# A change to a kernel

A Trainium2 kernel in raw Bass. Each change is traced through the code before it is run; then its result is given, and at the end why.

## The inputs

The reference program's inputs, by name, type and shape:

~~~text
x: float32 [16, 512, 512]
ctx_768: float32 [16, 512, 384]
L0_xattn_W_text: float32 [512, 512]
L0_xattn_b_text: float32 [512]
L0_xattn_W_audio: float32 [384, 512]
L0_xattn_b_audio: float32 [512]
L0_xattn_W_out: float32 [512, 512]
L0_xattn_b_out: float32 [512]
L0_xattn_g1: float32 [512]
L0_xattn_beta1: float32 [512]
L0_xattn_g2: float32 [512]
L0_xattn_beta2: float32 [512]
L0_xattn_g_out: float32 [512]
L0_xattn_beta_out: float32 [512]
~~~

## The kernel

This version passes the check below. Parts that the changes do not touch are left out, as marked.

~~~python
import concourse.bass as bass
from concourse import mybir
from contextlib import ExitStack
def cross_attention(nc, x_rows, x_cols, ctx_rows, ctx_cols, w_text, b_text, b_text_col, w_audio, w_audio_t, b_audio, b_audio_col,
                    w_out, b_out, g1, beta1, g2, beta2, g_out, beta_out, out):
    f32 = mybir.dt.float32
    f32r = mybir.dt.float32r
    ALU = mybir.AluOpType
    ACT = mybir.ActivationFunctionType
    AX = mybir.AxisListType
    P = 128
    BATCHES, _, ROWS_H = x_rows.shape
    H = w_out.shape[1]
    D = w_audio.shape[0]
    T = ROWS_H // H
    L = T * P
    KH = H // P
    KD = D // P
    assert T == 4 and KH == 4 and L == 512
    SCALE = float(H) ** -0.5
    EPS = 1e-5
    DMA = 16
    def done(b, per_batch, i):
        return b * per_batch + (i + 1)
    ctx = ExitStack()
    with ctx:
        def sb(name, shape, dt=f32):
            return ctx.enter_context(nc.sbuf_tensor(name, shape, dt))
        def sem(name):
            return ctx.enter_context(nc.semaphore(name))
# ... lines 31 to 34 left out
        go_row, be_row = sb("go_row", [P, H]), sb("be_row", [P, H])
        cols = sb("cols", [P, 6, KH])
        G1, BETA1, G2, BETA2, BA, BT = range(6)
        bias_cols = sb("bias_cols", [P, 2, KH])
        ident = sb("ident", [P, P])
# ... lines 40 to 42 left out
        MINUS_HALF, EPSILON, ZERO, ONE = range(4)
# ... lines 44 to 51 left out
        work = sb("work", [P, T, L])
        squares = sb("squares", [P, KH, L])
        diag_hi, diag_lo = sb("diag_hi", [P, T, P], f32r), sb("diag_lo", [P, T, P], f32r)
        qT_hi, qT_lo = sb("qT_hi", [P, KH, L], f32r), sb("qT_lo", [P, KH, L], f32r)
        kT_hi, kT_lo = sb("kT_hi", [P, KH, L], f32r), sb("kT_lo", [P, KH, L], f32r)
        pT_hi, pT_lo = sb("pT_hi", [P, T, L], f32r), sb("pT_lo", [P, T, L], f32r)
# ... lines 58 to 63 left out
        bank = [ctx.enter_context(nc.psum_tensor(f"bank{i}", [P, 512], f32)) for i in range(8)]
        A, B = bank[0:4], bank[4:8]
        wt_in, wa_in = q_raw, k_raw[:, 0:KD, :]
        wo_in, waT_in = work[:, :, :], c_in[:, :, :]
        ba_cols = y[:, :, 0:P]
        ba_row, bt_row = squares[:, 0, :], squares[:, 1, :]
        s_wt = [sem(f"wt_landed{c}") for c in range(KH)]
        s_wa = [sem(f"wa_landed{c}") for c in range(KD)]
# ... lines 72 to 75 left out
        s_ones, s_same = sem("ones_made"), sem("same_of_32_made")
        s_cols = sem("cols_landed")
        s_const = sem("constants_made")
        s_ident0 = sem("identity_cleared")
        s_wmean = sem("weight_means")
        s_bcent = sem("biases_centred")
        s_wthi, s_wtlo = sem("wt_hi_made"), sem("wt_lo_made")
        s_wahi, s_walo = sem("wa_hi_made"), sem("wa_lo_made")
        s_bacols = sem("ba_cols_made")
        s_wvmm, s_resmm = sem("wv_product"), sem("res_product")
        s_wvhi, s_wvlo, s_res = sem("wv_hi_made"), sem("wv_lo_made"), sem("res_row_made")
        s_xTin, s_cTin, s_cin, s_xin = sem("xT_landed"), sem("cT_landed"), sem("c_landed"), sem("x_landed")
        s_xThi, s_xTlo = sem("xT_hi_made"), sem("xT_lo_made")
        s_cThi, s_cTlo = sem("cT_hi_made"), sem("cT_lo_made")
        s_chi, s_clo = sem("c_hi_made"), sem("c_lo_made")
# ... lines 91 to 113 left out
        audio = Side("audio", cT_in, cT_hi, cT_lo, wa_hi, wa_lo, KD, k_raw, kT_hi, kT_lo, 0, G2, BETA2)
        text = Side("text", xT_in, xT_hi, xT_lo, wt_hi, wt_lo, KH, q_raw, qT_hi, qT_lo, 1, G1, BETA1)
        s_smm, s_smax, s_sbias, s_exp = (
            sem("scores_product"), sem("scores_max"), sem("scores_bias"), sem("exp_made"))
        s_pinv = sem("p_inv_made")
        s_ptr, s_phi, s_plo = sem("pT_in_psum"), sem("pT_hi_made"), sem("pT_lo_made")
        s_pcmm, s_pchi, s_pclo = sem("p_ctx_product"), sem("pcT_hi_made"), sem("pcT_lo_made")
        s_omm, s_y, s_ybn, s_ymv = (
            sem("output_product"), sem("y_summed"), sem("y_bn_stats"), sem("y_mean_var"))
        s_yvar, s_yrs, s_ymr, s_ybias = sem("y_var_made"), sem("y_rstd_made"), sem("y_mr_made"), sem("y_bias_made")
        s_yn, s_yg, s_yout = sem("y_normed"), sem("y_scaled"), sem("y_finished")
        s_stored = sem("out_stored")
        block = ctx.enter_context(nc.Block())
        @block.sync
        def _(sp):
            def load_xT(b):
                sp.dma_start(xT_in[:, :, :], x_cols[b, :, :]
                             .rearrange("p (c l) -> p c l", c=KH)).then_inc(s_xTin, DMA)
            def load_cT(b):
                sp.dma_start(cT_in[:, :, :], ctx_cols[b, :, :]
                             .rearrange("p (c l) -> p c l", c=KD)).then_inc(s_cTin, DMA)
            def load_c(b):
                sp.dma_start(c_in[:, :, :], ctx_rows[b, :, :]
                             .rearrange("p (t d) -> p t d", t=T)).then_inc(s_cin, DMA)
            def load_x(b):
                sp.dma_start(y[:, :, :], x_rows[b, :, :]
                             .rearrange("p (t h) -> p t h", t=T)).then_inc(s_xin, DMA)
            for inp, src, w, w_src, landed, w_landed, chunks in (
                    (cT_in, ctx_cols, wa_in, w_audio, s_cT0, s_wa, KD),
                    (xT_in, x_cols, wt_in, w_text, s_xT0, s_wt, KH)):
                for c in range(chunks):
                    sp.dma_start(w[:, c, :], w_src[c * P:(c + 1) * P, :]).then_inc(w_landed[c], DMA)
                    sp.dma_start(inp[:, c, :], src[0, :, c * L:(c + 1) * L]).then_inc(landed[c], DMA)
            sp.wait_ge(s_cTlo, KD)
            load_cT(1)
            sp.wait_ge(s_xTlo, KH)
            load_xT(1)
            sp.wait_ge(s_wvmm, KD)
            load_c(0)
            sp.wait_ge(s_resmm, 1)
            load_x(0)
            def step(b, next1=True, next2=True):
                if next2:
                    sp.wait_ge(s_xTlo, done(b + 1, KH, KH - 1))
                    load_xT(b + 2)
                    sp.wait_ge(s_cTlo, done(b + 1, KD, KD - 1))
                    load_cT(b + 2)
                if next1:
                    sp.wait_ge(s_clo, done(b, T, T - 1))
                    load_c(b + 1)
                if not next1:
                    for t in range(T):
                        sp.wait_ge(s_yout, done(b, T, t))
                        sp.dma_start(out[b, :, t * H:(t + 1) * H], y[:, t, :]).then_inc(s_stored, DMA)
                    return
                sp.wait_ge(s_yout, done(b, T, T - 1))
                sp.dma_start(out[b, :, :].rearrange("p (t h) -> p t h", t=T), y[:, :, :]).then_inc(s_stored, DMA)
                sp.wait_ge(s_stored, DMA * (b + 1))
                load_x(b + 1)
            step(0)
            with sp.Fori(1, BATCHES - 2) as b:
                step(b)
            step(BATCHES - 2, next2=False)
            step(BATCHES - 1, next1=False, next2=False)
            sp.wait_ge(s_stored, DMA * (BATCHES - 1 + T))
        @block.tensor
        def _(pe):
            def product(psum, pairs, chunks, before_chunk=lambda k: None, after_chunk=lambda k: None):
                for k in range(chunks):
                    before_chunk(k)
# ... lines 184 to 194 left out
            def tile_product(t, left_hi, left_lo, right_hi, right_lo, chunks, psum, before_chunk=lambda k: None):
                return product(psum, halves(t, left_hi, left_lo, right_hi, right_lo), chunks, before_chunk)
# ... lines 197 to 224 left out
            def project_text(b, c, after_chunk=lambda k: None):
                pe.wait_ge(s_xTlo, done(b, KH, KH - 1))
                pe.wait_ge(audio.biased, done(b, KH, c))
                project(text, c, after_chunk)
            def sum_partitions(side, b, bank, last_reader):
                pe.wait_ge(*last_reader)
                pe.wait_ge(side.fold_made, done(b, 2, 1))
                nc.tensor.matmul(bank[:, 0:L // 32], same_of_32[:, :], side.folded[:, :], start=True,
                                 stop=True).then_inc(side.summed, 1)
            def spread(side, b, bank):
                pe.wait_ge(side.diag_made, done(b, 2, 1))
                for diag in (diag_hi, diag_lo):
                    last = nc.tensor.matmul(bank[:, :], ones[:, :], diag[:, :, :].rearrange("p t i -> p (t i)"),
                                            start=(diag is diag_hi), stop=(diag is diag_lo))
                last.then_inc(side.spread, 1)
            def scores(b):
                pe.wait_ge(text.lo_made, done(b, KH, 0))
                def chunk(k):
                    pe.wait_ge(audio.lo_made, done(b, KH, k))
                    if k:
                        pe.wait_ge(text.lo_made, done(b, KH, k))
                for t in range(T):
                    tile_product(t, qT_hi, qT_lo, kT_hi, kT_lo, KH, A[t][:, :],
                                 chunk if t == 0 else lambda k: None).then_inc(s_smm, 1)
            def probs_t(b):
                pe.wait_ge(s_exp, done(b, T, T - 1))
                for j in range(T):
                    for t in range(T):
                        last = nc.tensor.transpose(A[j][:, t * P:(t + 1) * P], work[:, t, j * P:(j + 1) * P],
                                                   ident[:, :])
                    last.then_inc(s_ptr, 1)
            def probs_ctx(b, i, after_chunk=lambda k: None):
                pe.wait_ge(s_clo, done(b, T, T - 1))
                pe.wait_ge(s_plo, done(b, T, T - 1))
                d = slice(i * P, (i + 1) * P)
                ch, cl = (lambda j: c_hi[:, j, d]), (lambda j: c_lo[:, j, d])
                ph, pl = (lambda j: pT_hi[:, j, :]), (lambda j: pT_lo[:, j, :])
                product(A[i][:, :], [(ch, ph), (cl, ph), (ch, pl)], T, after_chunk=after_chunk).then_inc(s_pcmm, 1)
            def output(b, tiles, next1=True):
                def chunk(k):
                    pe.wait_ge(s_pclo, done(b, KD, k))
                for t in tiles:
                    if next1:
                        pe.wait_ge(text.biased, done(b + 1, KH, t))
                    else:
                        pe.wait_ge(s_y, done(b - 1, T, t))
                    tile_product(t, pcT_hi, pcT_lo, wv_hi, wv_lo, KD, B[t][:, :],
                                 chunk if t == 0 else lambda k: None).then_inc(s_omm, 1)
            project_as_cut(audio, B, s_cThi, s_cTlo, s_wahi, s_walo)
            project_as_cut(text, A, s_xThi, s_xTlo, s_wthi, s_wtlo)
            pe.wait_ge(s_waT, DMA)
            pe.wait_ge(s_wo, DMA)
            for i in range(KD):
                pe.wait_ge(audio.biased, i + 1)
                for k in range(KH):
                    last = nc.tensor.matmul(B[i][:, :], waT_in[:, k, i * P:(i + 1) * P], wo_in[:, k, :],
                                            start=(k == 0), stop=(k == KH - 1))
                last.then_inc(s_wvmm, 1)
                if i == 0:
                    sum_partitions(audio, 0, B[3], (audio.biased, KH))
                elif i == 1:
                    pe.wait_ge(s_ones, 1)
                    spread(audio, 0, B[3])
            sum_partitions(text, 0, A[3], (text.biased, KH))
            pe.wait_ge(audio.normed, KH)
            pe.wait_ge(s_bacols, 1)
            for k in range(KH):
                last = nc.tensor.matmul(B[3][:, :], ba_cols[:, k, 0:P], wo_in[:, k, :],
                                        start=(k == 0), stop=(k == KH - 1))
            last.then_inc(s_resmm, 1)
            spread(text, 0, A[3])
            pe.wait_ge(s_const, 5)
            def step(b, first=False, next1=True):
                scores(b)
                if next1:
                    project_audio(b + 1, reused=not first)
                probs_t(b)
                if not next1:
                    for i in range(KD):
                        probs_ctx(b, i)
                    output(b, range(T), next1=False)
                    return
                project_text(b + 1, 0)
                project_text(b + 1, 1)
                sum_partitions(audio, b + 1, A[3], (s_plo, done(b, T, T - 1)))
                project_text(b + 1, 2)
                project_text(b + 1, 3, lambda k: k == 0 and spread(audio, b + 1, A[3]))
                probs_ctx(b, 0)
                probs_ctx(b, 1, lambda k: k == 2 and sum_partitions(
                    text, b + 1, A[3], (audio.normed, done(b + 1, KH, KH - 1))))
                probs_ctx(b, 2)
                spread(text, b + 1, A[3])
                output(b, range(T))
            step(0, first=True)
            with pe.Fori(1, BATCHES - 1) as b:
                step(b)
            step(BATCHES - 1, next1=False)
        @block.scalar
        def _(act):
            def cut_xT(b, chunks):
                if 0 in chunks:
                    act.wait_ge(s_xTin, DMA * b)
                for c in chunks:
                    nc.scalar.activation(xT_hi[:, c, :], xT_in[:, c, :], ACT.Copy).then_inc(s_xThi, 1)
# ... lines 329 to 339 left out
            def cut_c(b):
                act.wait_ge(s_cin, DMA * (b + 1))
                for t in range(T):
                    nc.scalar.activation(c_hi[:, t, :], c_in[:, t, :], ACT.Copy).then_inc(s_chi, 1)
            def square(side, b, chunks):
                if side is text and 0 in chunks:
                    act.wait_ge(audio.fold_made, done(b, 2, 1))
                for c in chunks:
                    act.wait_ge(side.biased, done(b, KH, c))
                    nc.scalar.activation(squares[:, c, :], side.raw[:, c, :], ACT.Square).then_inc(side.squared, 1)
            def variance(side, b, bank):
                act.wait_ge(side.summed, done(b, 1, 0))
                for g in range(4):
                    group = slice(32 * g, 32 * g + 32)
                    nc.scalar.activation(side.var[group, :],
                                         bank[group, 0:L // 32].rearrange("p (t g) -> p g t", g=4)[:, g, :],
                                         ACT.Identity, scale=1.0 / H,
                                         bias=consts[group, EPSILON, 0:1]).then_inc(side.var_made, 1)
            def cut_rstd(side, b):
                act.wait_ge(side.rstd_made, done(b, 1, 0))
                nc.scalar.activation(side.rstd_hi[:, :], side.rstd[:, :], ACT.Copy).then_inc(side.rstd_hi_made, 1)
# ... lines 361 to 371 left out
            def exps(b, tiles):
                for t in tiles:
                    act.wait_ge(s_sbias, done(b, T, t))
                    nc.scalar.activation(work[:, t, :], A[t][:, :], ACT.Exp, scale=SCALE,
                                         bias=s_bias[:, t:t + 1],
                                         accum_out=p_sum[:, t:t + 1]).then_inc(s_exp, 1)
            def probs_hi(b):
                for j in range(T):
                    act.wait_ge(s_ptr, done(b, T, j))
                    nc.scalar.activation(pT_hi[:, j, :], A[j][:, :], ACT.Copy).then_inc(s_phi, 1)
            def probs_ctx_hi(b, i):
                act.wait_ge(s_pcmm, done(b, KD, i))
                nc.scalar.activation(pcT_hi[:, i, :], A[i][:, :], ACT.Copy).then_inc(s_pchi, 1)
            def norm_y(b, by_tile=False):
                for t in range(T):
                    if by_tile or t == 0:
                        act.wait_ge(s_ybias, done(b, 1, t))
                    nc.scalar.activation(y[:, t, :], y[:, t, :], ACT.Identity, scale=y_rstd[:, t:t + 1],
                                         bias=y_bias[:, t:t + 1]).then_inc(s_yn, 1)
            first_hi(audio, wa_in, wa_hi, 0, s_cT0, s_cThi, s_wahi)
            first_hi(text, wt_in, wt_hi, KD, s_xT0, s_xThi, s_wthi)
            square(audio, 0, range(KH))
            act.wait_ge(s_const, 4)
            variance(audio, 0, B[3])
            square(text, 0, range(KH))
            cut_rstd(audio, 0)
            variance(text, 0, A[3])
            cut_rstd(text, 0)
            affine(audio, 0)
            for i in range(KD):
                act.wait_ge(s_wvmm, i + 1)
                nc.scalar.activation(wv_hi[:, i, :], B[i][:, :], ACT.Copy).then_inc(s_wvhi, 1)
            affine(text, 0)
            cut_xT(1, range(KH))
            def step(b, first=False, next1=True, next2=True):
                if next1:
                    if not first:
                        act.wait_ge(s_omm, done(b - 1, T, T - 1))
                    cut_cT(b + 1)
                exps(b, (0,))
                if not first:
                    norm_y(b - 1)
                exps(b, (1, 2, 3))
                cut_c(b)
                if next1:
                    square(audio, b + 1, range(KH))
                probs_hi(b)
                if next1:
                    variance(audio, b + 1, A[3])
                    square(text, b + 1, (0,))
                    cut_rstd(audio, b + 1)
# ... lines 423 to 444 left out
        def _(dve):
            def f(ap):
                return ap.bitcast(f32)
# ... lines 448 to 465 left out
            def centre_bias(side, row, column, col):
                row_mean(row, col, s_brows, 2 * DMA)
                dve.wait_ge(s_wmean, 2 * col + 2)
                nc.vector.tensor_scalar(bias_cols[:, side.bias, :], cols[:, column, :], w_mean[:, col:col + 1], None,
                                        ALU.add).then_inc(s_bcent, 1)
            def cut_xT(b, chunks):
                for c in chunks:
                    dve.wait_ge(s_xThi, done(b, KH, c))
                    nc.vector.tensor_tensor(xT_lo[:, c, :], xT_in[:, c, :], f(xT_hi[:, c, :]),
                                            ALU.subtract).then_inc(s_xTlo, 1)
# ... lines 476 to 480 left out
            def cut_c(b, t):
                dve.wait_ge(s_chi, done(b, T, t))
                nc.vector.tensor_tensor(c_lo[:, t, :], c_in[:, t, :], f(c_hi[:, t, :]),
                                        ALU.subtract).then_inc(s_clo, 1)
            def add_bias(side, b, chunks, banks=B):
                for c in chunks:
                    dve.wait_ge(side.product_made, done(b, KH, c))
                    nc.vector.tensor_scalar(side.raw[:, c, :], banks[c][:, :],
                                            bias_cols[:, side.bias, c:c + 1], None,
                                            ALU.add).then_inc(side.biased, 1)
            def fold(side, b):
                u32 = mybir.dt.uint32
                dve.wait_ge(side.added, done(b, KH - 1, KH - 2))
                nc.vector.transpose(squares[:, 1, :].bitcast(u32), squares[:, 0, :].bitcast(u32)).then_inc(side.fold_made, 1)
                dve.wait_ge(side.fold_made, done(b, 2, 0))
                nc.vector.reduce_sum(side.folded[:, :], squares[:, 1, :].rearrange("p (n i) -> p n i", i=32),
                                     AX.X).then_inc(side.fold_made, 1)
            def diagonals(side, b):
                for diag, column, made in ((diag_hi, side.rstd, side.rstd_made), (diag_lo, side.rstd_lo, side.rstd_lo_made)):
                    dve.wait_ge(made, done(b, 1, 0))
                    nc.vector.tensor_tensor(diag[:, :, :],
                                            ident[:, :].rearrange("p (o i) -> p o i", o=1).broadcast_to([P, T, P]),
                                            column[:, :].rearrange("p (t o) -> p t o", o=1).broadcast_to([P, T, P]),
                                            ALU.mult).then_inc(side.diag_made, 1)
# ... lines 505 to 513 left out
            def score_max(b, t):
                dve.wait_ge(s_smm, done(b, T, t))
                nc.vector.reduce_max(s_max[:, t:t + 1], A[t][:, :], AX.X).then_inc(s_smax, 1)
                dve.wait_ge(s_smax, done(b, T, t))
                nc.vector.tensor_scalar(s_bias[:, t:t + 1], s_max[:, t:t + 1], -SCALE, None,
                                        ALU.mult).then_inc(s_sbias, 1)
            def inverse_sums(b):
                dve.wait_ge(s_exp, done(b, T, T - 1))
                nc.vector.reciprocal(p_inv[:, :], p_sum[:, :]).then_inc(s_pinv, 1)
            def probs_lo(b):
                for j in range(T):
                    dve.wait_ge(s_phi, done(b, T, j))
                    nc.vector.tensor_tensor(pT_lo[:, j, :], A[j][:, :], f(pT_hi[:, j, :]),
                                            ALU.subtract).then_inc(s_plo, 1)
            def probs_ctx_lo(b, i):
                dve.wait_ge(s_pchi, done(b, KD, i))
                nc.vector.tensor_tensor(pcT_lo[:, i, :], A[i][:, :], f(pcT_hi[:, i, :]),
                                        ALU.subtract).then_inc(s_pclo, 1)
            def scale_and_shift(b, t):
                dve.wait_ge(s_yn, done(b, T, t))
                nc.vector.tensor_tensor(y[:, t, :], y[:, t, :], go_row[:, :], ALU.mult).then_inc(s_yg, 1)
                dve.wait_ge(s_yg, done(b, T, t))
                nc.vector.tensor_tensor(y[:, t, :], y[:, t, :], be_row[:, :], ALU.add).then_inc(s_yout, 1)
            def output_rows(b, t):
                if t == 0:
                    dve.wait_ge(s_pinv, done(b, 1, 0))
                dve.wait_ge(s_xres, done(b, T, t))
                dve.wait_ge(s_omm, done(b, T, t))
                nc.vector.scalar_tensor_tensor(out=y[:, t, :], in0=B[t][:, :], scalar=p_inv[:, t:t + 1],
                                               in1=y[:, t, :], op0=ALU.mult, op1=ALU.add).then_inc(s_y, 1)
                dve.wait_ge(s_y, done(b, T, t))
                nc.vector.bn_stats(y_bn[:, t, :], y[:, t, :]).then_inc(s_ybn, 1)
                dve.wait_ge(s_walo, 1)
                dve.wait_ge(s_ybn, done(b, T, t))
                nc.vector.bn_aggr(y_mv[:, t, :], y_bn[:, t, :]).then_inc(s_ymv, 1)
            first_lo(audio, wa_in, 0, s_wa, s_cThi, s_cTlo, s_wahi, s_walo)
            first_lo(text, wt_in, KD, s_wt, s_xThi, s_xTlo, s_wthi, s_wtlo)
            dve.wait_ge(s_cols, 6 * DMA)
            centre_bias(audio, ba_row, BA, KD + KH)
            centre_bias(text, bt_row, BT, KD + KH + 1)
            dve.wait_ge(s_bcent, 2)
            dve.wait_ge(s_walo, KD)
            add_bias(audio, 0, range(KH))
            dve.wait_ge(s_wtlo, KH)
            add_bias(text, 0, range(KH), A)
            dve.wait_ge(s_const, 4)
            nc.vector.tensor_copy(ones[:, :], consts[:, ONE, 0:1].broadcast_to([P, P])).then_inc(s_ones, 1)
            nc.vector.tensor_copy(ba_cols, cols[:, BA, :].rearrange("p (c o) -> p c o", o=1)
                                  .broadcast_to([P, KH, P])).then_inc(s_bacols, 1)
            dve.wait_ge(s_const, 5)
            same = same_of_32[:, :].rearrange("p (g i) -> p g i", i=32)
            nc.vector.reduce_sum(same[:, 0, :], ident[:, :].rearrange("p (g i) -> p i g", i=32),
                                 AX.X).then_inc(s_same, 1)
            dve.wait_ge(s_same, 1)
            nc.vector.tensor_copy(same[:, 1:4, :], same[:, 0:1, :].broadcast_to([P, 3, 32])).then_inc(s_same, 1)
            dve.wait_ge(s_same, 2)
            fold(audio, 0)
            diagonals(audio, 0)
            for c in range(KH):
                norm(audio, 0, c, B[3])
            fold(text, 0)
            diagonals(text, 0)
            for c in range(KH):
                cut(audio, 0, c)
# ... lines 578 to 589 left out
            def step(b, first=False, next1=True):
# ... lines 591 to 598 left out
                score_max(b, 2)
                score_max(b, 3)
                inverse_sums(b)
                for t in range(T):
                    if next1:
                        add_bias(audio, b + 1, (t,))
                    cut_c(b, t)
                probs_lo(b)
                if next1:
                    add_bias(text, b + 1, (0,))
                    fold(audio, b + 1)
# ... lines 610 to 637 left out
                else:
                    output_rows(b, 0)
                    for t in range(1, T):
                        output_rows(b, t)
                        scale_and_shift(b, t - 1)
                    scale_and_shift(b, T - 1)
            step(0, first=True)
            with dve.Fori(1, BATCHES - 1) as b:
                step(b)
            step(BATCHES - 1, next1=False)
        @block.gpsimd
        def _(pool):
            nc.gpsimd.memset(ident[:, :], 0.0).then_inc(s_ident0, 1)
            for const, value in ((MINUS_HALF, -0.5), (EPSILON, EPS), (ZERO, 0.0), (ONE, 1.0)):
                nc.gpsimd.memset(consts[:, const, :], value).then_inc(s_const, 1)
            for row, v in ((ba_row, b_audio), (bt_row, b_text)):
                pool.dma_start(row, v.rearrange("(a h) -> a h", a=1).partition_broadcast(P)).then_inc(s_brows, DMA)
            for i, v in enumerate((g1, beta1, g2, beta2, b_audio_col, b_text_col)):
                pool.dma_start(cols[:, i, :], v).then_inc(s_cols, DMA)
            pool.dma_start(waT_in, w_audio_t.rearrange("(c p) d -> p c d", p=P)).then_inc(s_waT, DMA)
            pool.dma_start(wo_in, w_out.rearrange("(c p) h -> p c h", p=P)).then_inc(s_wo, DMA)
            for row, v in ((res_row, b_out), (go_row, g_out), (be_row, beta_out)):
                pool.dma_start(row[:, :], v.rearrange("(a h) -> a h", a=1).partition_broadcast(P)).then_inc(s_rows, DMA)
            pool.wait_ge(s_ident0, 1)
            nc.gpsimd.affine_select(out=ident[:, :], in_=ident[:, :], compare_op=ALU.not_equal, fill=1.0,
                                    base=0, pattern=[[-1, P]], channel_multiplier=1).then_inc(s_const, 1)
            def add_squares(side, b, chunks=(1, 2, 3)):
                for c in chunks:
                    pool.wait_ge(side.squared, done(b, KH, c))
                    if c > 1:
                        pool.wait_ge(side.added, done(b, KH - 1, c - 2))
                    nc.gpsimd.tensor_tensor(squares[:, 0, :], squares[:, 0, :], squares[:, c, :],
                                            ALU.add).then_inc(side.added, 1)
            def inverse_deviation(side, b):
                pool.wait_ge(side.var_made, done(b, 4, 3))
                nc.gpsimd.tensor_tensor(side.rstd[:, :], side.var[:, :], consts[:, MINUS_HALF, :],
                                        ALU.pow).then_inc(side.rstd_made, 1)
                pool.wait_ge(side.rstd_hi_made, done(b, 1, 0))
                nc.gpsimd.tensor_tensor(side.rstd_lo[:, :], side.rstd[:, :], side.rstd_hi[:, :].bitcast(f32),
                                        ALU.subtract).then_inc(side.rstd_lo_made, 1)
            def add_residual(b, tiles):
                pool.wait_ge(s_xin, DMA * (b + 1))
                for t in tiles:
                    nc.gpsimd.tensor_tensor(y[:, t, :], y[:, t, :], res_row[:, :], ALU.add).then_inc(s_xres, 1)
            def norms(b, n, t):
                nc.gpsimd.tensor_tensor(y_var[:, t], y_mv[:, t, 1], consts[:, EPSILON, t], ALU.add).then_inc(s_yvar, 1)
                pool.wait_ge(s_yvar, done(b, 1, n))
                nc.gpsimd.tensor_tensor(y_rstd[:, t], y_var[:, t], consts[:, MINUS_HALF, t],
                                        ALU.pow).then_inc(s_yrs, 1)
                pool.wait_ge(s_yrs, done(b, 1, n))
                nc.gpsimd.tensor_tensor(y_mr[:, t], y_mv[:, t, 0], y_rstd[:, t], ALU.mult).then_inc(s_ymr, 1)
                pool.wait_ge(s_ymr, done(b, 1, n))
                nc.gpsimd.tensor_tensor(y_bias[:, t], consts[:, ZERO, t], y_mr[:, t],
                                        ALU.subtract).then_inc(s_ybias, 1)
            def finish(b):
                pool.wait_ge(s_ymv, done(b, T, T - 1))
                norms(b, 0, slice(0, T))
                for t in range(T):
                    pool.wait_ge(s_yn, done(b, T, t))
                    nc.gpsimd.tensor_tensor(y[:, t, :], y[:, t, :], go_row[:, :], ALU.mult).then_inc(s_yg, 1)
                    pool.wait_ge(s_yg, done(b, T, t))
                    nc.gpsimd.tensor_tensor(y[:, t, :], y[:, t, :], be_row[:, :], ALU.add).then_inc(s_yout, 1)
            def finish_last(b):
                for t in range(T):
                    pool.wait_ge(s_ymv, done(b, T, t))
                    norms(b, t, slice(t, t + 1))
            pool.wait_ge(s_const, 5)
            add_squares(audio, 0)
            inverse_deviation(audio, 0)
            add_squares(text, 0)
            inverse_deviation(text, 0)
            pool.wait_ge(s_res, 1)
            def step(b, first=False, next1=True):
                if not first:
# ... lines 712 to 725 left out
def kernel(**inputs):
# ... lines 727 to 730 left out
    P = 128
# ... lines 732 to 752 left out
    for name, a in given.items():
        a = _np.ascontiguousarray(a)
        arrays[f"in_{name}"] = a
        aps[name] = nc.dram_tensor(f"in_{name}", a.shape, _mybir.dt.from_np(a.dtype), kind="ExternalInput").ap()
    n, r, d = x.shape
    aps["out"] = nc.dram_tensor("out_rows", (n, P, (r // P) * d), _mybir.dt.float32, kind="ExternalOutput").ap()
# ... lines 759 to 762 left out
~~~

## The check

Each version is built for the chip and then run in the instruction-level simulator with its race detector on. The run must end, and the outputs must be finite and agree with the reference within bounds. A version can fail by a data race, a semaphore race, a deadlock, NaN or inf, wrong values, a read of memory that it has not written, or a refusal by the build. The simulator fills memory that was never written with NaN and refuses most reads of bytes that still belong to an earlier tile. The race detector takes semaphore waits and drains, with what follows from them, as order. Queue order serves between TensorE's matmuls and transposes, except in the row-tile case below; on another engine it does not order a compute instruction's write after an earlier compute instruction's read, whatever the distance. It also counts as data races, when nothing orders them, two engines on one PSUM bank and 32-partition quadrant, reads included; two matmuls from different row tiles of one tiling mode into one bank and quadrant; and two Pool instructions in which different Q7 cores both read or both write the same 16 partitions, the cores being counted from each operand's start partition. A wait on an engine's compute instruction covers its earlier compute instructions. Most reads of SBUF or PSUM bytes last written under another tensor's name are refused, padding included.

## Change 1, to the kernel above

~~~diff
--- before.py
+++ after.py
@@ -84,7 +84,8 @@
         s_bacols = sem("ba_cols_made")
         s_wvmm, s_resmm = sem("wv_product"), sem("res_product")
         s_wvhi, s_wvlo, s_res = sem("wv_hi_made"), sem("wv_lo_made"), sem("res_row_made")
-        s_xTin, s_cTin, s_cin, s_xin = sem("xT_landed"), sem("cT_landed"), sem("c_landed"), sem("x_landed")
+        s_xTin, s_cTin, s_cin = sem("xT_landed"), sem("cT_landed"), sem("c_landed")
+        s_xin = [sem(f"x_tile{t}_landed") for t in range(T)]
         s_xThi, s_xTlo = sem("xT_hi_made"), sem("xT_lo_made")
         s_cThi, s_cTlo = sem("cT_hi_made"), sem("cT_lo_made")
         s_chi, s_clo = sem("c_hi_made"), sem("c_lo_made")
@@ -122,7 +123,7 @@
             sem("output_product"), sem("y_summed"), sem("y_bn_stats"), sem("y_mean_var"))
         s_yvar, s_yrs, s_ymr, s_ybias = sem("y_var_made"), sem("y_rstd_made"), sem("y_mr_made"), sem("y_bias_made")
         s_yn, s_yg, s_yout = sem("y_normed"), sem("y_scaled"), sem("y_finished")
-        s_stored = sem("out_stored")
+        s_stored = [sem(f"out_tile{t}_stored") for t in range(T)]
         block = ctx.enter_context(nc.Block())
         @block.sync
         def _(sp):
@@ -135,9 +136,8 @@
             def load_c(b):
                 sp.dma_start(c_in[:, :, :], ctx_rows[b, :, :]
                              .rearrange("p (t d) -> p t d", t=T)).then_inc(s_cin, DMA)
-            def load_x(b):
-                sp.dma_start(y[:, :, :], x_rows[b, :, :]
-                             .rearrange("p (t h) -> p t h", t=T)).then_inc(s_xin, DMA)
+            def load_x(b, t):
+                sp.dma_start(y[:, t, :], x_rows[b, :, t * H:(t + 1) * H]).then_inc(s_xin[t], DMA)
             for inp, src, w, w_src, landed, w_landed, chunks in (
                     (cT_in, ctx_cols, wa_in, w_audio, s_cT0, s_wa, KD),
                     (xT_in, x_cols, wt_in, w_text, s_xT0, s_wt, KH)):
@@ -151,7 +151,8 @@
             sp.wait_ge(s_wvmm, KD)
             load_c(0)
             sp.wait_ge(s_resmm, 1)
-            load_x(0)
+            for t in range(T):
+                load_x(0, t)
             def step(b, next1=True, next2=True):
                 if next2:
                     sp.wait_ge(s_xTlo, done(b + 1, KH, KH - 1))
@@ -161,21 +162,20 @@
                 if next1:
                     sp.wait_ge(s_clo, done(b, T, T - 1))
                     load_c(b + 1)
-                if not next1:
-                    for t in range(T):
+                for t in range(T + 1):
+                    if t < T:
                         sp.wait_ge(s_yout, done(b, T, t))
-                        sp.dma_start(out[b, :, t * H:(t + 1) * H], y[:, t, :]).then_inc(s_stored, DMA)
-                    return
-                sp.wait_ge(s_yout, done(b, T, T - 1))
-                sp.dma_start(out[b, :, :].rearrange("p (t h) -> p t h", t=T), y[:, :, :]).then_inc(s_stored, DMA)
-                sp.wait_ge(s_stored, DMA * (b + 1))
-                load_x(b + 1)
+                        sp.dma_start(out[b, :, t * H:(t + 1) * H], y[:, t, :]).then_inc(s_stored[t], DMA)
+                    if t and next1:
+                        sp.wait_ge(s_stored[t - 1], DMA * (b + 1))
+                        load_x(b + 1, t - 1)
             step(0)
             with sp.Fori(1, BATCHES - 2) as b:
                 step(b)
             step(BATCHES - 2, next2=False)
             step(BATCHES - 1, next1=False, next2=False)
-            sp.wait_ge(s_stored, DMA * (BATCHES - 1 + T))
+            for t in range(T):
+                sp.wait_ge(s_stored[t], DMA * BATCHES)
         @block.tensor
         def _(pe):
             def product(psum, pairs, chunks, before_chunk=lambda k: None, after_chunk=lambda k: None):
@@ -237,7 +237,17 @@
                     last = nc.tensor.matmul(bank[:, :], ones[:, :], diag[:, :, :].rearrange("p t i -> p (t i)"),
                                             start=(diag is diag_hi), stop=(diag is diag_lo))
                 last.then_inc(side.spread, 1)
-            def scores(b):
+            def scores_by_chunk(b):
+                for k in range(KH):
+                    pe.wait_ge(audio.lo_made, k + 1)
+                    pe.wait_ge(text.lo_made, k + 1)
+                    for t in range(T):
+                        for n, (l, r) in enumerate(halves(t, qT_hi, qT_lo, kT_hi, kT_lo)):
+                            last = nc.tensor.matmul(A[t][:, :], l(k), r(k), start=(k == 0 and n == 0),
+                                                    stop=(k == KH - 1 and n == 2))
+                        if k == KH - 1:
+                            last.then_inc(s_smm, 1)
+            def scores(b, after_tile=lambda t: None):
                 pe.wait_ge(text.lo_made, done(b, KH, 0))
                 def chunk(k):
                     pe.wait_ge(audio.lo_made, done(b, KH, k))
@@ -246,20 +256,31 @@
                 for t in range(T):
                     tile_product(t, qT_hi, qT_lo, kT_hi, kT_lo, KH, A[t][:, :],
                                  chunk if t == 0 else lambda k: None).then_inc(s_smm, 1)
+                    after_tile(t)
+            def transpose_probs(b, t, j, bank):
+                return nc.tensor.transpose(bank[:, t * P:(t + 1) * P], work[:, t, j * P:(j + 1) * P], ident[:, :])
             def probs_t(b):
                 pe.wait_ge(s_exp, done(b, T, T - 1))
                 for j in range(T):
                     for t in range(T):
-                        last = nc.tensor.transpose(A[j][:, t * P:(t + 1) * P], work[:, t, j * P:(j + 1) * P],
-                                                   ident[:, :])
+                        last = transpose_probs(b, t, j, A[j])
                     last.then_inc(s_ptr, 1)
-            def probs_ctx(b, i, after_chunk=lambda k: None):
+            def probs_t_of_tile(b, t):
+                pe.wait_ge(s_y, done(b - 1, T, T - 1))
+                pe.wait_ge(s_exp, done(b, T, t))
+                for j in range(T):
+                    last = transpose_probs(b, t, j, B[j])
+                    if t == T - 1:
+                        last.then_inc(s_ptr, 1)
+            def probs_ctx(b, i, by_tile=False, after_chunk=lambda k: None):
                 pe.wait_ge(s_clo, done(b, T, T - 1))
-                pe.wait_ge(s_plo, done(b, T, T - 1))
+                def chunk(j):
+                    if by_tile or j == 0:
+                        pe.wait_ge(s_plo, done(b, T, j if by_tile else T - 1))
                 d = slice(i * P, (i + 1) * P)
                 ch, cl = (lambda j: c_hi[:, j, d]), (lambda j: c_lo[:, j, d])
                 ph, pl = (lambda j: pT_hi[:, j, :]), (lambda j: pT_lo[:, j, :])
-                product(A[i][:, :], [(ch, ph), (cl, ph), (ch, pl)], T, after_chunk=after_chunk).then_inc(s_pcmm, 1)
+                product(A[i][:, :], [(ch, ph), (cl, ph), (ch, pl)], T, chunk, after_chunk).then_inc(s_pcmm, 1)
             def output(b, tiles, next1=True):
                 def chunk(k):
                     pe.wait_ge(s_pclo, done(b, KD, k))
@@ -267,58 +288,60 @@
                     if next1:
                         pe.wait_ge(text.biased, done(b + 1, KH, t))
                     else:
-                        pe.wait_ge(s_y, done(b - 1, T, t))
+                        pe.wait_ge(s_plo, done(b, T, T - 1))
                     tile_product(t, pcT_hi, pcT_lo, wv_hi, wv_lo, KD, B[t][:, :],
                                  chunk if t == 0 else lambda k: None).then_inc(s_omm, 1)
             project_as_cut(audio, B, s_cThi, s_cTlo, s_wahi, s_walo)
             project_as_cut(text, A, s_xThi, s_xTlo, s_wthi, s_wtlo)
             pe.wait_ge(s_waT, DMA)
             pe.wait_ge(s_wo, DMA)
-            for i in range(KD):
-                pe.wait_ge(audio.biased, i + 1)
+            for i in range(KD + 1):
+                if i < KD:
+                    pe.wait_ge(audio.biased, i + 1)
+                else:
+                    pe.wait_ge(audio.normed, KH)
+                    pe.wait_ge(s_bacols, 1)
                 for k in range(KH):
-                    last = nc.tensor.matmul(B[i][:, :], waT_in[:, k, i * P:(i + 1) * P], wo_in[:, k, :],
-                                            start=(k == 0), stop=(k == KH - 1))
-                last.then_inc(s_wvmm, 1)
-                if i == 0:
-                    sum_partitions(audio, 0, B[3], (audio.biased, KH))
-                elif i == 1:
-                    pe.wait_ge(s_ones, 1)
-                    spread(audio, 0, B[3])
-            sum_partitions(text, 0, A[3], (text.biased, KH))
-            pe.wait_ge(audio.normed, KH)
-            pe.wait_ge(s_bacols, 1)
-            for k in range(KH):
-                last = nc.tensor.matmul(B[3][:, :], ba_cols[:, k, 0:P], wo_in[:, k, :],
-                                        start=(k == 0), stop=(k == KH - 1))
-            last.then_inc(s_resmm, 1)
+                    left = waT_in[:, k, i * P:(i + 1) * P] if i < KD else ba_cols[:, k, 0:P]
+                    last = nc.tensor.matmul(B[i][:, :], left, wo_in[:, k, :], start=(k == 0), stop=(k == KH - 1))
+                    if (i, k) == (1, 0):
+                        sum_partitions(audio, 0, B[3], (audio.biased, KH))
+                    elif (i, k) == (2, 0):
+                        pe.wait_ge(s_ones, 1)
+                        spread(audio, 0, B[3])
+                    elif (i, k) == (2, 2):
+                        sum_partitions(text, 0, A[3], (text.biased, KH))
+                last.then_inc(s_wvmm if i < KD else s_resmm, 1)
             spread(text, 0, A[3])
             pe.wait_ge(s_const, 5)
-            def step(b, first=False, next1=True):
-                scores(b)
-                if next1:
-                    project_audio(b + 1, reused=not first)
+            def step(b, first=False):
+                if first:
+                    scores_by_chunk(b)
+                else:
+                    scores(b)
+                project_audio(b + 1, reused=not first)
                 probs_t(b)
-                if not next1:
-                    for i in range(KD):
-                        probs_ctx(b, i)
-                    output(b, range(T), next1=False)
-                    return
                 project_text(b + 1, 0)
                 project_text(b + 1, 1)
                 sum_partitions(audio, b + 1, A[3], (s_plo, done(b, T, T - 1)))
                 project_text(b + 1, 2)
                 project_text(b + 1, 3, lambda k: k == 0 and spread(audio, b + 1, A[3]))
                 probs_ctx(b, 0)
-                probs_ctx(b, 1, lambda k: k == 2 and sum_partitions(
+                probs_ctx(b, 1, after_chunk=lambda k: k == 2 and sum_partitions(
                     text, b + 1, A[3], (audio.normed, done(b + 1, KH, KH - 1))))
                 probs_ctx(b, 2)
                 spread(text, b + 1, A[3])
                 output(b, range(T))
+            def last_step(b):
+                scores(b, lambda t: t and probs_t_of_tile(b, t - 1))
+                probs_t_of_tile(b, T - 1)
+                for i in range(KD):
+                    probs_ctx(b, i, by_tile=True)
+                output(b, range(T), next1=False)
             step(0, first=True)
             with pe.Fori(1, BATCHES - 1) as b:
                 step(b)
-            step(BATCHES - 1, next1=False)
+            last_step(BATCHES - 1)
         @block.scalar
         def _(act):
             def cut_xT(b, chunks):
@@ -375,15 +398,15 @@
                     nc.scalar.activation(work[:, t, :], A[t][:, :], ACT.Exp, scale=SCALE,
                                          bias=s_bias[:, t:t + 1],
                                          accum_out=p_sum[:, t:t + 1]).then_inc(s_exp, 1)
-            def probs_hi(b):
+            def probs_hi(b, banks):
                 for j in range(T):
                     act.wait_ge(s_ptr, done(b, T, j))
-                    nc.scalar.activation(pT_hi[:, j, :], A[j][:, :], ACT.Copy).then_inc(s_phi, 1)
+                    nc.scalar.activation(pT_hi[:, j, :], banks[j][:, :], ACT.Copy).then_inc(s_phi, 1)
             def probs_ctx_hi(b, i):
                 act.wait_ge(s_pcmm, done(b, KD, i))
                 nc.scalar.activation(pcT_hi[:, i, :], A[i][:, :], ACT.Copy).then_inc(s_pchi, 1)
-            def norm_y(b, by_tile=False):
-                for t in range(T):
+            def norm_y(b, tiles=range(T), by_tile=False):
+                for t in tiles:
                     if by_tile or t == 0:
                         act.wait_ge(s_ybias, done(b, 1, t))
                     nc.scalar.activation(y[:, t, :], y[:, t, :], ACT.Identity, scale=y_rstd[:, t:t + 1],
@@ -393,15 +416,17 @@
             square(audio, 0, range(KH))
             act.wait_ge(s_const, 4)
             variance(audio, 0, B[3])
-            square(text, 0, range(KH))
+            square(text, 0, (0, 1))
             cut_rstd(audio, 0)
+            square(text, 0, (2, 3))
             variance(text, 0, A[3])
+            affine(audio, 0, (0,))
             cut_rstd(text, 0)
-            affine(audio, 0)
+            affine(audio, 0, (1, 2, 3, 4))
+            affine(text, 0)
             for i in range(KD):
                 act.wait_ge(s_wvmm, i + 1)
                 nc.scalar.activation(wv_hi[:, i, :], B[i][:, :], ACT.Copy).then_inc(s_wvhi, 1)
-            affine(text, 0)
             cut_xT(1, range(KH))
             def step(b, first=False, next1=True, next2=True):
                 if next1:
@@ -410,13 +435,17 @@
                     cut_cT(b + 1)
                 exps(b, (0,))
                 if not first:
-                    norm_y(b - 1)
-                exps(b, (1, 2, 3))
+                    norm_y(b - 1, (0, 1))
+                exps(b, (1,))
+                if not first:
+                    norm_y(b - 1, (2, 3))
+                exps(b, (2, 3))
+                if not next1:
+                    probs_hi(b, B)
                 cut_c(b)
                 if next1:
                     square(audio, b + 1, range(KH))
-                probs_hi(b)
-                if next1:
+                    probs_hi(b, A)
                     variance(audio, b + 1, A[3])
                     square(text, b + 1, (0,))
                     cut_rstd(audio, b + 1)
@@ -520,10 +549,10 @@
             def inverse_sums(b):
                 dve.wait_ge(s_exp, done(b, T, T - 1))
                 nc.vector.reciprocal(p_inv[:, :], p_sum[:, :]).then_inc(s_pinv, 1)
-            def probs_lo(b):
+            def probs_lo(b, banks):
                 for j in range(T):
                     dve.wait_ge(s_phi, done(b, T, j))
-                    nc.vector.tensor_tensor(pT_lo[:, j, :], A[j][:, :], f(pT_hi[:, j, :]),
+                    nc.vector.tensor_tensor(pT_lo[:, j, :], banks[j][:, :], f(pT_hi[:, j, :]),
                                             ALU.subtract).then_inc(s_plo, 1)
             def probs_ctx_lo(b, i):
                 dve.wait_ge(s_pchi, done(b, KD, i))
@@ -546,20 +575,8 @@
                 dve.wait_ge(s_walo, 1)
                 dve.wait_ge(s_ybn, done(b, T, t))
                 nc.vector.bn_aggr(y_mv[:, t, :], y_bn[:, t, :]).then_inc(s_ymv, 1)
-            first_lo(audio, wa_in, 0, s_wa, s_cThi, s_cTlo, s_wahi, s_walo)
-            first_lo(text, wt_in, KD, s_wt, s_xThi, s_xTlo, s_wthi, s_wtlo)
-            dve.wait_ge(s_cols, 6 * DMA)
-            centre_bias(audio, ba_row, BA, KD + KH)
-            centre_bias(text, bt_row, BT, KD + KH + 1)
-            dve.wait_ge(s_bcent, 2)
-            dve.wait_ge(s_walo, KD)
-            add_bias(audio, 0, range(KH))
-            dve.wait_ge(s_wtlo, KH)
-            add_bias(text, 0, range(KH), A)
             dve.wait_ge(s_const, 4)
             nc.vector.tensor_copy(ones[:, :], consts[:, ONE, 0:1].broadcast_to([P, P])).then_inc(s_ones, 1)
-            nc.vector.tensor_copy(ba_cols, cols[:, BA, :].rearrange("p (c o) -> p c o", o=1)
-                                  .broadcast_to([P, KH, P])).then_inc(s_bacols, 1)
             dve.wait_ge(s_const, 5)
             same = same_of_32[:, :].rearrange("p (g i) -> p g i", i=32)
             nc.vector.reduce_sum(same[:, 0, :], ident[:, :].rearrange("p (g i) -> p i g", i=32),
@@ -567,11 +584,23 @@
             dve.wait_ge(s_same, 1)
             nc.vector.tensor_copy(same[:, 1:4, :], same[:, 0:1, :].broadcast_to([P, 3, 32])).then_inc(s_same, 1)
             dve.wait_ge(s_same, 2)
+            first_lo(audio, wa_in, 0, s_wa, s_cThi, s_cTlo, s_wahi, s_walo)
+            first_lo(text, wt_in, KD, s_wt, s_xThi, s_xTlo, s_wthi, s_wtlo)
+            dve.wait_ge(s_cols, 6 * DMA)
+            centre_bias(audio, ba_row, BA, KD + KH)
+            centre_bias(text, bt_row, BT, KD + KH + 1)
+            nc.vector.tensor_copy(ba_cols, cols[:, BA, :].rearrange("p (c o) -> p c o", o=1)
+                                  .broadcast_to([P, KH, P])).then_inc(s_bacols, 1)
+            dve.wait_ge(s_bcent, 2)
+            dve.wait_ge(s_walo, KD)
+            add_bias(audio, 0, range(KH))
+            dve.wait_ge(s_wtlo, KH)
+            add_bias(text, 0, range(KH), A)
             fold(audio, 0)
             diagonals(audio, 0)
+            fold(text, 0)
             for c in range(KH):
                 norm(audio, 0, c, B[3])
-            fold(text, 0)
             diagonals(text, 0)
             for c in range(KH):
                 cut(audio, 0, c)
@@ -599,11 +628,14 @@
                 score_max(b, 2)
                 score_max(b, 3)
                 inverse_sums(b)
+                if not next1:
+                    probs_lo(b, B)
                 for t in range(T):
                     if next1:
                         add_bias(audio, b + 1, (t,))
                     cut_c(b, t)
-                probs_lo(b)
+                if next1:
+                    probs_lo(b, A)
                 if next1:
                     add_bias(text, b + 1, (0,))
                     fold(audio, b + 1)
@@ -639,8 +671,8 @@
                     output_rows(b, 0)
                     for t in range(1, T):
                         output_rows(b, t)
-                        scale_and_shift(b, t - 1)
-                    scale_and_shift(b, T - 1)
+                    for t in range(1, T):
+                        scale_and_shift(b, t)
             step(0, first=True)
             with dve.Fori(1, BATCHES - 1) as b:
                 step(b)
@@ -650,6 +682,9 @@
             nc.gpsimd.memset(ident[:, :], 0.0).then_inc(s_ident0, 1)
             for const, value in ((MINUS_HALF, -0.5), (EPSILON, EPS), (ZERO, 0.0), (ONE, 1.0)):
                 nc.gpsimd.memset(consts[:, const, :], value).then_inc(s_const, 1)
+            pool.wait_ge(s_ident0, 1)
+            nc.gpsimd.affine_select(out=ident[:, :], in_=ident[:, :], compare_op=ALU.not_equal, fill=1.0,
+                                    base=0, pattern=[[-1, P]], channel_multiplier=1).then_inc(s_const, 1)
             for row, v in ((ba_row, b_audio), (bt_row, b_text)):
                 pool.dma_start(row, v.rearrange("(a h) -> a h", a=1).partition_broadcast(P)).then_inc(s_brows, DMA)
             for i, v in enumerate((g1, beta1, g2, beta2, b_audio_col, b_text_col)):
@@ -658,9 +693,6 @@
             pool.dma_start(wo_in, w_out.rearrange("(c p) h -> p c h", p=P)).then_inc(s_wo, DMA)
             for row, v in ((res_row, b_out), (go_row, g_out), (be_row, beta_out)):
                 pool.dma_start(row[:, :], v.rearrange("(a h) -> a h", a=1).partition_broadcast(P)).then_inc(s_rows, DMA)
-            pool.wait_ge(s_ident0, 1)
-            nc.gpsimd.affine_select(out=ident[:, :], in_=ident[:, :], compare_op=ALU.not_equal, fill=1.0,
-                                    base=0, pattern=[[-1, P]], channel_multiplier=1).then_inc(s_const, 1)
             def add_squares(side, b, chunks=(1, 2, 3)):
                 for c in chunks:
                     pool.wait_ge(side.squared, done(b, KH, c))
@@ -676,8 +708,8 @@
                 nc.gpsimd.tensor_tensor(side.rstd_lo[:, :], side.rstd[:, :], side.rstd_hi[:, :].bitcast(f32),
                                         ALU.subtract).then_inc(side.rstd_lo_made, 1)
             def add_residual(b, tiles):
-                pool.wait_ge(s_xin, DMA * (b + 1))
                 for t in tiles:
+                    pool.wait_ge(s_xin[t], DMA * (b + 1))
                     nc.gpsimd.tensor_tensor(y[:, t, :], y[:, t, :], res_row[:, :], ALU.add).then_inc(s_xres, 1)
             def norms(b, n, t):
                 nc.gpsimd.tensor_tensor(y_var[:, t], y_mv[:, t, 1], consts[:, EPSILON, t], ALU.add).then_inc(s_yvar, 1)
@@ -689,18 +721,22 @@
                 pool.wait_ge(s_ymr, done(b, 1, n))
                 nc.gpsimd.tensor_tensor(y_bias[:, t], consts[:, ZERO, t], y_mr[:, t],
                                         ALU.subtract).then_inc(s_ybias, 1)
+            def scale_and_shift(b, t):
+                pool.wait_ge(s_yn, done(b, T, t))
+                nc.gpsimd.tensor_tensor(y[:, t, :], y[:, t, :], go_row[:, :], ALU.mult).then_inc(s_yg, 1)
+                pool.wait_ge(s_yg, done(b, T, t))
+                nc.gpsimd.tensor_tensor(y[:, t, :], y[:, t, :], be_row[:, :], ALU.add).then_inc(s_yout, 1)
             def finish(b):
                 pool.wait_ge(s_ymv, done(b, T, T - 1))
                 norms(b, 0, slice(0, T))
                 for t in range(T):
-                    pool.wait_ge(s_yn, done(b, T, t))
-                    nc.gpsimd.tensor_tensor(y[:, t, :], y[:, t, :], go_row[:, :], ALU.mult).then_inc(s_yg, 1)
-                    pool.wait_ge(s_yg, done(b, T, t))
-                    nc.gpsimd.tensor_tensor(y[:, t, :], y[:, t, :], be_row[:, :], ALU.add).then_inc(s_yout, 1)
+                    scale_and_shift(b, t)
             def finish_last(b):
                 for t in range(T):
                     pool.wait_ge(s_ymv, done(b, T, t))
                     norms(b, t, slice(t, t + 1))
+                    if t == 1:
+                        scale_and_shift(b, 0)
             pool.wait_ge(s_const, 5)
             add_squares(audio, 0)
             inverse_deviation(audio, 0)
~~~

### Trace

**Step 1. The hunks in order.**
- `s_xin` becomes four semaphores, one per tile of `y`; `s_stored` likewise.
- `load_x(b, t)` loads one tile. The prologue issues four. SP `step` stores tile t, then waits for the store of t-1 and reloads it. The final wait becomes `DMA * BATCHES` per tile.
- PE gains `scores_by_chunk`, `after_tile`, `transpose_probs` and `probs_t_of_tile` (banks B). `probs_ctx` gains `by_tile`, and the last `output` waits on `s_plo`.
- The PE prologue nests two sums and the audio spread (A[3], B[3]) in the wv products. `last_step` is new.
- ACT: `probs_hi` takes banks, `norm_y` takes tiles, and the prologue's squares, affine, `cut_rstd` and wv copies are reordered.
- DVE: `probs_lo` takes banks, constants move to the front, `fold(text, 0)` precedes `norm(audio)`, and in the last batch `scale_and_shift` covers only tiles 1 to 3.
- Pool: `affine_select` moves forward, `add_residual` waits per tile, and `scale_and_shift` is split out. `finish_last` now finishes tile 0 itself, on `s_yg` and `s_yout`.

**Step 2. SP loads and stores.** For b=0: wait `s_yout` 1, store tile 0; wait 2, store tile 1; wait `s_stored[0]` ≥ 16, `load_x(1, 0)`. At t=4 only tile 3 is reloaded. A middle b=3 waits `s_stored[0]` ≥ 64. Is more than one DMA in flight per semaphore? The next store of tile t needs `s_yout` of the next batch, which follows `pool.wait_ge(s_xin[t], DMA * (b + 1))`, which follows the reload, which follows the full count of the previous store. Each semaphore has one DMA at a time, as the Trainium skill's DMA page asks. The last batch brings each `s_stored[t]` to 16·BATCHES, matching the final wait.

**Step 3. Constants moved forward.** `dve.wait_ge(s_const, 4)` now has `affine_select` close behind the four memsets. The fifth count comes from the same Pool engine, later in order, and it waits on `s_ident0`. `ones` reads `consts`, written by then; `same` reads `ident` after count 5. `ba_cols` reads `cols` after `s_cols` ≥ 96. PE's `sum_partitions` waits on `fold_made`, and DVE issues `fold` only after `s_same` ≥ 2. Every byte has a writer first.

**Step 4. PE prologue.** At (1,0), `sum_partitions(audio)` writes B[3] after `audio.biased` 4, while B[1] is accumulating. Does its start clear B[1]'s bits? The Trainium skill's PSUM page limits the clear to the output's own bank. At (2,0) the spread into B[3] waits on `diag_made`, which follows `rstd_made` and `var_made` 4, so ACT has finished reading B[3]. At (2,2) the text sum uses A[3] after `text.biased` 4. i=3 writes B[3] after `audio.normed` 4. `diag_hi` is rewritten for text only after `norm(audio)`, which reads the spread. `waT_in` is last read in the i=2 group, so `load_c(0)` after `s_wvmm` 3 is sound.

**Step 5. ACT prologue.** `square(text, 0, (2, 3))` follows `cut_rstd(audio, 0)`. Pool's `inverse_deviation(audio)` needs exactly that cut before `add_squares(text)`, so there is no cycle. `affine(text, 0)` now precedes the wv copies; the bodies of `affine` and `norm` and DVE's lines after `cut(audio, 0, c)` are left out. Whether a wv remainder stands before the text norms there cannot be shown.

**Step 6. `scores_by_chunk`.** For k=0 the waits are 1 and 1, and all four A banks start. For k=3 the waits are 4 and 4, and each bank's last product increments `s_smm`. There is one start per bank, at k=0, n=0. A[3] is now written after only the first `text.lo_made`. Can a text norm still be reading it? The left-out DVE lines decide; nothing printed shows a fault.

**Step 7. `last_step`.** After tile 1, PE waits for `s_y` of the previous batch and `s_exp` of tile 0. Could this hang? DVE overwrites `p_inv` in `inverse_sums(b)`, and printed lines from `score_max(b, 2)` to there contain no `output_rows(b - 1)`, so the four `s_y` counts stand before `score_max(b, 2)`. ACT runs exp 0, norms 0 and 1, exp 1, norms 2 and 3, exps 2 and 3. PE has issued score tiles 0 and 1 by its first wait. For j=0..3 the transposes of t=3 increment `s_ptr`, giving four counts. B banks are rewritten by `output` only after all `s_plo`. `probs_ctx` writes A after all exps. ACT and DVE both put the probability halves before `cut_c`, and PE waits for both. No loop forms.

**Step 8. The end of the last batch.** Let the base of `s_yg` and `s_yout` be 4b. Pool runs `norms` for tiles 0 and 1, then:
`pool.wait_ge(s_yn, done(b, T, t))`, multiply tile 0 with `.then_inc(s_yg, 1)`, `pool.wait_ge(s_yg, done(b, T, t))` which is ≥ 4b+1, add with `.then_inc(s_yout, 1)`.
DVE runs `output_rows` for 0 to 3, then tile 1: wait `s_yn` ≥ 4b+2, multiply with `s_yg` +1, wait `s_yg` ≥ 4b+2, add with `s_yout` +1.

Is DVE's tile 1 multiply ordered behind Pool's tile 0 multiply? `s_yn` 4b+2 comes from ACT's tile 1 norm, which needs the second `s_ybias`. Pool issues that in `norms(b, 1, ...)`, before `scale_and_shift(b, 0)`. `output_rows` waits on `s_pinv`, `s_xres`, `s_omm`, `s_y`, `s_walo` and `s_ybn`; none comes from Pool's new pair. The two increments of `s_yg` are therefore unordered. If DVE's lands first, Pool's wait for 4b+1 is met while its own tile 0 product is unfinished.

**Step 9. `s_yout` in the same place.** SP waits 4b+1 and stores `y[:, 0, :]`. DVE's tile 1 add waits for `s_yg` 4b+2, which needs both multiplies but not Pool's tile 0 add. DVE's `s_yout` increment can thus supply 4b+1 before tile 0 is finished. Pool starting earlier in time is not order. In the unchanged middle batches all these increments come from Pool alone, so the fault is confined to the last batch.

**Step 10. Weighing.** The SP split, banks B and the prologue nesting close on printed waits, apart from the unseen text-norm lines. The mixed use of `s_yg` and `s_yout` by Pool and DVE has no ordering line. Its first form is a wait that either engine's increment can meet; an unordered tile 0 access would follow from it. The forecast is a semaphore race in the last batch.

Verdict before the run: it fails with a semaphore race (chance of passing: 8 in 100).

### Result

The version failed with a semaphore race.

~~~text
SemaphoreRace: DVE (I-2206) increments semaphore 201:y_scaled from 61 to 62 and is not ordered after Pool (I-2445)'s wait for it >= 61, which can be met by Pool (I-2443) (incremented it to 61) and also by this update: on hardware the wait may pass after either.
~~~

## Trying a fix

Step 8 found this: `I-2443` is Pool's tile 0 multiply, `I-2445` the add whose wait for 61 `DVE` `I-2206`, tile 1's multiply, can meet. Step 9's `s_yout` shares it. One `DVE` wait for Pool's finished tile 0 orders both semaphores and keeps the split.

~~~diff
--- before.py
+++ after.py
@@ -672,4 +672,5 @@
                     for t in range(1, T):
                         output_rows(b, t)
+                    dve.wait_ge(s_yout, done(b, T, 0))
                     for t in range(1, T):
                         scale_and_shift(b, t)
~~~

Count 61 of `s_yout` can now come only from Pool's add, which follows Pool's wait on `s_yg`. Every DVE increment of either semaphore follows it, so SP's wait for 61 is safe too. Pool's tile 0 needs ACT's norm and `s_ymv`, which DVE gives before the new wait, so no cycle forms. The counts still reach 64. The left-out text-norm lines remain the main risk of a second fault. Chance of passing: 83 in 100.

The patched version passed the check.

The run confirms that one DVE wait closes both counts; it was not run on a chip. The patch cures the fault with more order than needed: tile 1's multiply now waits for Pool's tile 0 add as well, though the two touch different tiles, so that overlap is given up. A wait on `s_yg` before the multiply and one on `s_yout` before the add would keep it, untried.

## Why change 1 failed

A wait for a count may share its semaphore with another engine only if no increment of that engine that the wait does not count, ordered after neither the wait nor the increments that the wait counted, could supply the count. Before the change DVE alone finished all four tiles of the last batch, and Pool alone finished those of the earlier batches, so within a batch one engine's own order kept each count in line. The change left the semaphores shared while it split the tiles.

A chip can be harmed, by the code: once both multiplies have counted, both adds may run, and DVE's `s_yout` increment can release SP's store of tile 0 before Pool's add has landed. This is likely rather than shown; not run.

The trace in hindsight. The forecast was right, by the true cause. Step 8 decided it: it shows that no wait of `output_rows` comes from Pool's new pair. Step 9 adds the same fault on `s_yout`, and the patched version's wait covers both. Steps 5 and 6 left the text norms open on left-out lines, and step 7 inferred the place of `output_rows(b - 1)` from a gap. The patched version's pass shows that the checker finds nothing there, because the patch touches none of it; about the chip it settles nothing.

To carry over. When part of a tile loop moves to another engine, list every semaphore that both engines now increment, and for each wait ask whether an increment of the other engine that it does not count, ordered after neither the wait nor the increments that it counts, could supply the count.
